# A change to a kernel

A Trainium2 kernel in raw Bass. Each change is traced through the code before it is run; then its result is given, and at the end why.

## The inputs

From the reference program:

~~~python
kernel_name = 'mk_gnn_resnorm_d4_gnn_r32_ae50f5'
~~~

The reference program's inputs, by name, type and shape:

~~~text
x: float32 [3125, 128]
src: int32 [100000]
dst: int32 [100000]
edge_type_500: int32 [100000]
L0_gnn_rel_emb: float32 [500, 128]
L0_gnn_W_neighbor: float32 [128, 128]
L0_gnn_loop_weight: float32 [128, 128]
L1_gnn_query_kernel: float32 [128, 128]
L1_gnn_query_bias: float32 [128]
L1_gnn_key_kernel: float32 [128, 128]
L1_gnn_key_bias: float32 [128]
L1_gnn_kernel: float32 [128, 128]
L1_gnn_bias: float32 [128]
L2_gnn_weight: float32 [128, 128]
L3_gnn_W1: float32 [128, 128]
L3_gnn_b1: float32 [128]
L3_gnn_W2: float32 [128, 128]
L3_gnn_b2: float32 [128]
~~~

## The kernel

This version passes the check below. Parts that the changes do not touch are left out, as marked.

~~~python
import concourse.bass as bass
from concourse import mybir
from contextlib import ExitStack
F32, BF16, F16, I32 = mybir.dt.float32, mybir.dt.bfloat16, mybir.dt.float16, mybir.dt.int32
ALU = mybir.AluOpType
ACT = mybir.ActivationFunctionType
AX = mybir.AxisListType
ds = bass.ds
N = 3125
E = 100000
D = 128
P = 128
NREL = 500
SB = -(-N // P)
TB = -(-NREL // P)
CW = 448
NC = -(-N // CW)
NP = NC * CW
# ... lines 19 to 31 left out
class Steps:
# ... lines 33 to 37 left out
    def done_here(self):
        self.n += 1
        self.eng.sem_inc(self.sem, 1)
# ... lines 41 to 45 left out
def hold(eng, sem, value, passed):
    eng.wait_ge(sem, value)
    eng.sem_inc(passed, 1)
class Mem:
    pass
def allocate(nc, ctx):
# ... lines 52 to 56 left out
    m.passed = ctx.enter_context(nc.semaphore("passed"))
    m.minus_half = sb("minus_half", [P, SB + NRB], F32)
    m.ps = ctx.enter_context(nc.psum_tensor("ps", [P, 8, 512], F32))
    m.bank = [m.ps[:, i, :] for i in range(8)]
    return m
def edge_tables(nc, m, src, dst, typ, base_d, t):
    with ExitStack() as ctx:
# ... lines 64 to 87 left out
        turned = ctx.enter_context(nc.semaphore("tables_turned"))
# ... lines 89 to 128 left out
        def _(v):
# ... lines 130 to 151 left out
            for j in range(14):
                k, h = j // 2, j % 2
                n = 4 * TG if h == 0 else 3 * TG
                v.wait_ge(turned, j + 1)
# ... lines 156 to 161 left out
            v.wait_ge(turned, 15)
# ... lines 163 to 166 left out
        def _(pe):
            pe.wait_ge(idr, 1)
            pe.wait_ge(ready, 1)
            for j in range(14):
# ... lines 171 to 173 left out
                for g in range(4 if h == 0 else 3):
                    last = nc.tensor.transpose(m.bank[j % 6][:, g * TG:(g + 1) * TG], fl[:, k, 4 * h + g, :],
                                               m.ident[0:TG, 0:TG])
                last.then_inc(turned, 1)
            nc.tensor.transpose(m.bank[7][0:1, 0:TG], worst[:, 0:1], m.ident[0:TG, 0:TG]).then_inc(turned, 1)
def count_edges(nc, m, t):
    with ExitStack() as ctx:
        sb = lambda name, shape, dt: ctx.enter_context(nc.sbuf_tensor(name, shape, dt))
        widths = (W * SB, W * TB, P, P)
        hot = [[sb(f"hot{k}{h}", [P, U, n], BF16) for h in range(2)] for k, n in enumerate(widths)]
        names = ("hot_ready mm_done bank_free src_added any_keys any_hot any_used any_summed any_copied").split()
        (hot_ready, mm_done, bank_free, src_added, any_keys, any_hot, any_used, any_summed, any_copied) = \
            (ctx.enter_context(nc.semaphore(n)) for n in names)
        block = ctx.enter_context(nc.Block())
# ... lines 188 to 193 stand in the diff
            v.sem_inc(src_added, 1)
            def one_hots(r, h, ready):
                for k in range(4):
                    n = widths[k]
                    last = v.tensor_tensor(hot[k][h][:, :, :],
                                           t.iota[:, 0:n].unsqueeze(1).to_broadcast([P, U, n]),
                                           t.key[k][:, ds(U * r, U)].unsqueeze(2).to_broadcast([P, U, n]),
                                           op=ALU.is_equal)
                last.then_inc(ready, 1)
            def add(r, h):
                _, base = nc.values_load_multi_w_load_instructions(
                    t.base[0:1, ds(U * r, U)], engines=(mybir.EngineType.DVE,), min_val=0, max_val=N - 1,
                    skip_runtime_bounds_check_because="minima of node numbers")
                for u in range(U):
# ... lines 208 to 227 left out
            with v.Else():
                FAR = 10000.0
                v.sem_inc(any_used, 2)
                with v.Fori(0, NW) as w:
# ... lines 232 to 248 left out
                    v.tensor_copy(t.rt[:, :, ds(w * W, W)],
                                  m.bank[1][:, 0:W * TB].rearrange("p (b d) -> p b d", d=W)).then_inc(any_copied, 1)
        @block.tensor
        def _(pe):
            bad = pe.value_load(t.bad[0:1, 0:1], min_val=0, max_val=1)
            with pe.If(bad == 0):
                with pe.Fori(0, NU // 2) as i:
                    for h in range(2):
                        r = 2 * i + h
                        pe.wait_ge(hot_ready, r + 1)
                        for u in range(U):
                            pe.wait_ge(bank_free, U * r + u + 1)
                            nc.tensor.matmul(m.bank[U * h + u][:, 0:W * SB], hot[2][h][:, u, :],
                                             hot[0][h][:, u, :], start=True, stop=True)
                            nc.tensor.matmul(m.bank[U * h + u][:, W * SB:W * (SB + TB)], hot[3][h][:, u, :],
# ... lines 264 to 270 stand in the diff
                            for u in range(U):
                                start, stop = first and h + u == 0, final and h == 1 and u == U - 1
                                nc.tensor.matmul(m.bank[0][:, 0:W * SB], hot[2][h][:, u, :],
                                                 hot[0][h][:, u, :], start=start, stop=stop)
                                last = nc.tensor.matmul(m.bank[1][:, 0:W * TB], hot[3][h][:, u, :],
                                                        hot[1][h][:, u, :], start=start, stop=stop)
                            last.then_inc(any_used, 1)
                    pair(0, True, False)
                    with pe.Fori(1, NU // 2 - 1) as i:
                        pair(i, False, False)
                    pair(NU // 2 - 1, False, True)
                    pe.sem_inc(any_summed, 1)
def chunk_rows(a, c):
    return a[ds(c * CW, CW), :].rearrange("(j p) f -> p j f", p=RB)
# ... lines 285 to 289 left out
def load_and_split(nc, m, tag, rows, scale, parts):
    with ExitStack() as ctx:
        x = ctx.enter_context(nc.sbuf_tensor(f"{tag}_split_x", [P, SB, D], F32))
        loaded = ctx.enter_context(nc.semaphore(f"{tag}_all_loaded"))
        step = ctx.enter_context(nc.semaphore(f"{tag}_split_step"))
# ... lines 295 to 299 left out
        def _(v):
            s = Steps(v, step)
            v.wait_ge(loaded, 16)
            if scale is not None:
                s.link(v.tensor_tensor(x[:, :, :], x[:, :, :], scale[:, :].unsqueeze(2).to_broadcast([P, SB, D]),
                                       op=ALU.mult))
            split3(v, s, [q[:, :, :] for q in parts], x[:, :, :])
def relation_sums(nc, m, t, rel, aggr_d):
    with ExitStack() as ctx:
        sb = lambda name, shape, dt: ctx.enter_context(nc.sbuf_tensor(name, shape, dt))
        x = sb("rel_x", [P, TB, D], F32)
        parts = [sb(f"rel_part{k}", [P, TB, D], BF16) for k in range(3)]
        out = sb("rel_out", [P, CW], F32)
        loaded = ctx.enter_context(nc.semaphore("rel_loaded"))
        zeroed = ctx.enter_context(nc.semaphore("rel_zeroed"))
        step = ctx.enter_context(nc.semaphore("rel_step"))
        split = ctx.enter_context(nc.semaphore("rel_split"))
# ... lines 317 to 336 stand in the diff
            split3(v, s, [q[:, :, :] for q in parts], x[:, :, :])
# ... lines 338 to 350 stand in the diff
                                                t.rt[:, b, ds(c * CW, CW)],
                                                start=k + b == 0, stop=k == 2 and b == TB - 1)
                last.then_inc(summed, 1)
def degrees(nc, m, deg_d):
    with ExitStack() as ctx:
        sb = lambda name, shape, dt: ctx.enter_context(nc.sbuf_tensor(name, shape, dt))
        ones = sb("deg_ones", [P, 1], BF16)
        row = sb("deg_row", [1, ND], F32)
        junk = sb("deg_junk", [P, NP], BF16)
        outdeg = sb("out_deg", [P, SB], F32)
        rowed = ctx.enter_context(nc.semaphore("deg_rowed"))
        oned = ctx.enter_context(nc.semaphore("deg_oned"))
        summed = ctx.enter_context(nc.semaphore("deg_summed"))
        stored = ctx.enter_context(nc.semaphore("deg_stored"))
# ... lines 365 to 369 left out
        def _(sp):
            sp.wait_ge(rowed, NC + 2)
# ... lines 372 to 379 left out
        def _(pe):
            pe.wait_ge(oned, 1)
            with pe.Fori(0, NC) as c:
# ... lines 383 to 400 left out
        def _(v):
            v.memset(ones[:, :], 1.0).then_inc(oned, 1)
            v.memset(row[:, :], 0.0).then_inc(rowed, 1)
            v.wait_ge(rowed, 1)
            with v.Fori(0, NC) as c:
# ... lines 406 to 414 left out
def layer_norm(v, s, m, y, o, st, mv, sd, normed, rooted, c):
# ... lines 416 to 421 left out
    last.then_inc(normed, 1)
    v.wait_ge(rooted, 2 * c + 2)
# ... lines 424 to 427 left out
def inverse_roots(pool, m, mv, sd, normed, rooted, c):
    pool.wait_ge(normed, c + 1)
    pool.tensor_tensor(sd[:, :], mv[:, :, 1], m.eps[0:RB, :], op=ALU.add).then_inc(rooted, 1)
    pool.wait_ge(rooted, 2 * c + 1)
    pool.tensor_tensor(sd[:, :], sd[:, :], m.minus_half[0:RB, 0:RPC], op=ALU.pow).then_inc(rooted, 1)
def store_rows(sp, out, o, c, stored):
    if out.shape[0] >= NP or not isinstance(c, int) or c < NC - 1:
        sp.dma_start(chunk_rows(out, c), o[:, :, :]).then_inc(stored, 16)
        return 16
    full = (N - c * CW) // RB
    at = c * CW + full * RB
    sp.dma_start(out[c * CW:at, :].rearrange("(j p) f -> p j f", p=RB), o[:, 0:full, :]).then_inc(stored, 16)
    sp.dma_start(out[at:N, :], o[0:N - at, full, :]).then_inc(stored, 16)
    return 32
def graph_conv(nc, m, tag, parts, weight, post, out, residual=None, bias=None, loop_weight=None, aggr_d=None,
               relu=False, norm=True):
    with ExitStack() as ctx:
        sb = lambda name, shape, dt: ctx.enter_context(nc.sbuf_tensor(f"{tag}_{name}", shape, dt))
        w = sb("w", [P, D], F32)
        wl = sb("wl", [P, D], F32)
        bb = sb("bias", [RB, D], F32)
        aggt = sb("aggt", [P, CW], F32)
        aggr = sb("aggr", [P, CW], F32)
        xr = sb("xr", [RB, RPC, D], F32)
        xt = sb("xt", [P, CW], F32)
        y = sb("y", [RB, RPC, D], F32)
        o = sb("o", [RB, RPC, D], F32)
        st = sb("st", [RB, RPC, 6], F32)
# ... lines 456 to 471 stand in the diff
            if bias is not None:
# ... lines 473 to 490 stand in the diff
                    for b in range(SB):
                        last = nc.tensor.matmul(bank_agg[:, 0:CW], parts[k][:, b, :], m.at[:, b, ds(c * CW, CW)],
                                                start=k + b == 0, stop=k == 2 and b == SB - 1)
                last.then_inc(summed, 1)
                if loop_weight is not None:
                    pe.wait_ge(rows_loaded, 16 * nl * (c + 1))
                    for j in range(RPC):
# ... lines 498 to 509 stand in the diff
                last.then_inc(mixed, 1)
        @block.scalar
        def _(act):
# ... lines 513 to 523 stand in the diff
            if norm:
                with pool.Fori(0, NC) as c:
# ... lines 526 to 539 stand in the diff
                if bias is not None:
                    s.link(v.tensor_tensor(y[:, :, :], y[:, :, :], bb[:, :].unsqueeze(1).to_broadcast(flat),
                                           op=ALU.add))
                if loop_weight is not None:
                    s.link(v.tensor_tensor(y[:, :, :], y[:, :, :],
                                           bank_loop[0:RB, :].rearrange("p (j f) -> p j f", f=D), op=ALU.add))
                if relu:
                    s.link(v.tensor_single_scalar(y[:, :, :], y[:, :, :], 0.0, op=ALU.max))
                if residual is not None:
                    v.wait_ge(rows_loaded, 16 * nl * (c + 1))
# ... lines 550 to 556 stand in the diff
                    v.tensor_copy(o[:, :, :], y[:, :, :]).then_inc(finished, 1)
                return s.n
            v.wait_ge(w_loaded, 16 * nw)
            n = 1 + (bias is not None) + (loop_weight is not None) + relu + (residual is not None) + \
                (RPC + 1 if norm else 0)
            with v.Fori(0, NC) as c:
                s = Steps(v, step, n * c)
                assert body(c, s) == n
HEADS = 8
HD = D // HEADS
NX = 6
KS = NX * HD
KM = KS + 3
Q_PIECES = (0, 1, 0, 1, 2, 0)
K_PIECES = (0, 0, 1, 1, 0, 2)
VW = 32
DG = 5
NDG = SB // DG
def add_loops(nc, m, tag, sign):
    with ExitStack() as ctx:
        block = ctx.enter_context(nc.Block())
        @block.vector
        def _(v):
            for b in range(SB):
                a = m.at[:, b, b * P:(b + 1) * P]
                v.tensor_tensor(a, a, m.identb[:, :], op=ALU.add if sign > 0 else ALU.subtract)
def turn_counts(nc, m, ad):
    with ExitStack() as ctx:
        rows = [ctx.enter_context(nc.sbuf_tensor(f"turn_rows{h}", [P, ND], BF16)) for h in range(2)]
# ... lines 586 to 591 stand in the diff
        def _(pe):
            with pe.Fori(0, SB) as i:
                for half, (lo, n) in enumerate(((0, first), (first, second))):
                    pe.wait_ge(evac[half], i)
                    for b in range(n):
                        last = nc.tensor.matmul(m.bank[4 * half + b // 4][:, (b % 4) * P:(b % 4 + 1) * P],
                                                m.at[:, lo + b, ds(i * P, P)], m.identb[:, :],
                                                start=True, stop=True)
                    last.then_inc(turned, 1)
        def copy_out(half, copy, wait, i, h):
            wait(turned, 2 * i + 1 + half)
            lo, n = ((0, first), (first, second))[half]
            full = n // 4
            copy(rows[h][:, lo * P:(lo + 4 * full) * P].rearrange("p (k n) -> p k n", n=512),
                 m.ps[:, 4 * half:4 * half + full, :], n % 4 == 0)
            if n % 4:
                copy(rows[h][:, (lo + 4 * full) * P:(lo + n) * P],
# ... lines 609 to 620 stand in the diff
                body(2 * k + 1, 1, k)
# ... lines 622 to 633 stand in the diff
                body(2 * k + 1, 1, k)
# ... lines 635 to 650 stand in the diff
        w = sb("w", [P, 3, D], F32)
        b2 = sb("b2", [P, 2], F32)
        xr = sb("xr", [RB, RPC, D], F32)
        xt = sb("xt", [P, CW], F32)
        qk = [sb(f"qk{k}", [P, CW], F32) for k in range(2)]
        pieces = [sb(f"pieces{k}", [P, 3, CW], BF16) for k in range(2)]
        vals = sb("vals", [RB, RPC, HEADS, VW], F32)
# ... lines 658 to 672 stand in the diff
                sp.dma_start(b2[:, k:k + 1], a.rearrange("(p a) -> p a", a=1)).then_inc(w_loaded, 16)
            sp.wait_ge(oned, 1)
            for h in range(HEADS):
                sp.dma_start(ks[KS:KM, h, :], onesb[:, :]).then_inc(padded, 16)
            for a in (qs, ks):
# ... lines 678 to 697 stand in the diff
                for j in range(RPC):
                    last = nc.tensor.transpose(m.bank[0][:, j * RB:(j + 1) * RB], xr[:, j, :], m.ident[0:RB, 0:RB])
# ... lines 700 to 727 stand in the diff
            v.memset(vals[:, :, :, HD + 1:VW], 0.0)
            v.memset(vals[:, :, :, HD:HD + 1], 1.0).then_inc(vset, 1)
# ... lines 730 to 744 stand in the diff
def score_maxima(nc, m, qs, ks):
    with ExitStack() as ctx:
        sb = lambda name, shape, dt: ctx.enter_context(nc.sbuf_tensor("max_" + name, shape, dt))
        HH = HEADS // 2
        mall = sb("mall", [P, SB, HEADS], F32)
        with ExitStack() as c2:
            sb2 = lambda name, shape, dt: c2.enter_context(nc.sbuf_tensor("max_" + name, shape, dt))
            kk = sb2("keys", [KS, HH, NP], BF16)
            q = [sb2(f"q{i}", [KS, HH, P], BF16) for i in range(2)]
            mask = sb2("mask", [P, NC, CW], BF16)
            junk = [sb2(f"junk{i}", [P, 4 - i, CW], BF16) for i in range(2)]
            mx = sb2("mx", [P, HH, 2], F32)
            names = "keys_loaded q_used scored maxed masked stepped".split()
            sems = {n: c2.enter_context(nc.semaphore("max_" + n)) for n in names}
            keys_loaded, q_used, scored, maxed, masked, stepped = (sems[n] for n in names)
            block = c2.enter_context(nc.Block())
            q_loaded = [c2.enter_context(nc.semaphore(f"max_q_loaded{i}")) for i in range(2)]
            banks = (slice(0, 4), slice(4, NC))
            per = 2 * HH
            @block.sync
            def _(sp):
# ... lines 766 to 776 stand in the diff
                    with sp.Fori(0, SB // 2) as i:
                        load(2 * i + 1, (at + 1) % 2, at + 2 * i)
                        load(2 * i + 2, at % 2, at + 2 * i + 1)
            @block.tensor
            def _(pe):
                for hh in range(2):
                    at = hh * SB
                    def scores(b, slot, uses):
                        r = at + b
                        pe.wait_ge(q_loaded[slot], 16 * uses)
                        for h in range(HH):
                            for part in range(2):
                                pe.wait_ge(maxed, per * r + 2 * h + part + 1)
                                for k in range(4 - part):
                                    last = nc.tensor.matmul(m.bank[4 * part + k][:, 0:CW], q[slot][:, h, :],
                                                            kk[:, h, (4 * part + k) * CW:(4 * part + k + 1) * CW],
                                                            start=True, stop=True)
                                last.then_inc(scored, 1)
                    pe.wait_ge(keys_loaded, 16 * (hh + 1))
                    scores(0, at % 2, at // 2 + 1)
                    with pe.Fori(0, SB // 2) as i:
                        scores(2 * i + 1, (at + 1) % 2, (at + 1) // 2 + 1 + i)
# ... lines 799 to 804 stand in the diff
                    at = hh * SB
                    with v.Fori(0, SB) as b:
                        r = at + b
                        v.tensor_single_scalar(mask[:, :, :],
                                               m.at[:, ds(b, 1), 0:NP].rearrange("p a (k n) -> p (a k) n", n=CW),
                                               1.0, op=ALU.min).then_inc(masked, 1)
                        v.wait_ge(masked, r + 1)
                        for h in range(HH):
                            for part in range(2):
                                v.wait_ge(scored, per * r + 2 * h + part + 1)
                                hold(v, maxed, per * r + 2 * h + part + 1, m.passed)
                                v.tensor_tensor_reduce(
                                    out=junk[part][:, :, :],
                                    in0=m.ps[:, banks[part], 0:CW], in1=mask[:, banks[part], :], scale=1.0, scalar=0.0, op0=ALU.mult, op1=ALU.max, accum_out=mx[:, h, part:part + 1])\
                                 .then_inc(maxed, 1)
# ... lines 820 to 826 stand in the diff
            rows = sb2("rows", [3 * HEADS, ND], BF16)
            step = c2.enter_context(nc.semaphore("neg_step"))
            split = c2.enter_context(nc.semaphore("neg_split"))
            turned = c2.enter_context(nc.semaphore("neg_turned"))
            rowed = c2.enter_context(nc.semaphore("neg_rowed"))
            stored = c2.enter_context(nc.semaphore("neg_stored"))
            block = c2.enter_context(nc.Block())
            @block.vector
            def _(v):
                s = Steps(v, step)
                s.link(v.tensor_single_scalar(mall[:, :, :], mall[:, :, :], -1.0, op=ALU.mult))
                split3(v, s, [pcs[:, :, k, :] for k in range(3)], mall[:, :, :])
                v.memset(rows[0:1, 0:1], 0.0).then_inc(split, 1)
                v.wait_ge(split, 1)
                v.wait_ge(turned, 1)
# ... lines 842 to 844 left out
            def _(pe):
                pe.wait_ge(split, 1)
# ... lines 847 to 849 left out
                last.then_inc(turned, 1)
# ... lines 851 to 856 left out
def attend(nc, m, x1, qs, ks, vd, ad, bias, out):
    with ExitStack() as ctx:
        sb = lambda name, shape, dt: ctx.enter_context(nc.sbuf_tensor("att_" + name, shape, dt))
        q = sb("q", [KM, HEADS, CW], BF16)
        k = [sb(f"k{i}", [KM, HEADS, P], BF16) for i in range(DG)]
        vv = [sb(f"v{i}", [P, HEADS, VW], F32) for i in range(DG)]
        a = [sb(f"a{i}", [P, CW], BF16) for i in range(DG)]
        e = [sb(f"e{i}", [P, 2, CW], F32) for i in range(2)]
        p = [sb(f"p{i}", [P, 2, CW], F32) for i in range(2)]
        acc = e[0]
        bb = sb("bias", [RB, D], F32)
        xr = sb("xr", [RB, RPC, D], F32)
        y = sb("y", [RB, RPC, D], F32)
        o = sb("o", [RB, RPC, D], F32)
        rden = sb("rden", [RB, 2, RPC, HEADS // 2], F32)
        st = sb("st", [RB, RPC, 6], F32)
# ... lines 873 to 882 stand in the diff
        PB = SB * HP
        E0, W0, S0 = 2, 2, DG * HP
# ... lines 885 to 891 stand in the diff
                        hold(sp, summed, HP * ((c * NDG + g) * DG + i + 1), m.passed)
                        row = (g * DG + i) * P
                        sp.dma_start(k[i][:, :, :], ks[:, :, ds(row, P)]).then_inc(slot_loaded[i], 16)
                        sp.dma_start(a[i][:, :], ad[ds(row, P), ds(c * CW, CW)]).then_inc(slot_loaded[i], 16)
                        sp.dma_start(vv[i][:, :, :], vd[ds(row, P), :].rearrange("p (h w) -> p h w", w=VW))\
# ... lines 897 to 912 stand in the diff
                    pe.wait_ge(exped, n - 1 + E0)
                    for z in range(2):
                        last = nc.tensor.matmul(m.bank[2 * (h % 2) + z][:, 0:CW], k[i][:, 2 * h + z, :],
                                                q[:, 2 * h + z, :], start=True, stop=True)
                    last.then_inc(scored, 1)
                def sums(n, i, h, start, stop):
                    pe.wait_ge(weighed, n + 1 + W0)
                    for z in range(2):
                        head = 2 * h + z
                        at = VW * (head % 4)
                        last = nc.tensor.matmul(m.bank[4 + head // 4][at:at + VW, 0:CW],
                                                vv[i][:, head, :], p[h % 2][:, z, :], start=start, stop=stop)
                    last.then_inc(summed, 1)
                def group(g, first, final):
# ... lines 927 to 943 left out
                        last = nc.tensor.transpose(m.bank[6 + z][0:RB, j * P:(j + 1) * P],
                                                   acc[:, z, j * RB:(j + 1) * RB], m.ident[:, :])
                last.then_inc(turned, 1)
        @block.scalar
        def _(act):
            act.sem_inc(exped, E0)
            with act.Fori(0, NC) as c:
                with act.Fori(0, SB) as d:
                    for h in range(HP):
                        n = (c * SB + d) * HP + h
                        act.wait_ge(scored, n + 1)
                        act.wait_ge(weighed, n - 1 + W0)
                        nc.scalar.activation(e[h % 2][:, :, :], m.ps[:, 2 * (h % 2):2 * (h % 2) + 2, 0:CW],
# ... lines 957 to 962 stand in the diff
            with v.Fori(0, NC) as c:
                with v.Fori(0, NDG) as g:
                    for i in range(DG):
                        v.wait_ge(slot_loaded[i], 48 * (c * NDG + g + 1))
                        for h in range(HP):
                            n = ((c * NDG + g) * DG + i) * HP + h
                            v.wait_ge(exped, n + 1 + E0)
                            v.wait_ge(summed, n - 1 + S0)
                            v.scalar_tensor_tensor(p[h % 2][:, :, :], e[h % 2][:, :, :], 1.0,
                                                   a[i][:, :].unsqueeze(1).to_broadcast([P, 2, CW]),
                                                   op0=ALU.min, op1=ALU.mult).then_inc(weighed, 1)
                s = Steps(v, step, (6 + RPC + 1) * c)
# ... lines 975 to 981 stand in the diff
                s.wait()
                half = D // 2
                for z in range(2):
                    s.done(v.tensor_tensor(y[:, :, z * half:(z + 1) * half].rearrange("p j (h f) -> p j h f", f=HD),
                                           sums[z][:, :, :, 0:HD],
                                           rden[:, z, :, :].unsqueeze(3).to_broadcast([RB, RPC, HEADS // 2, HD]),
                                           op=ALU.mult))
                v.wait_ge(x_loaded, 16 * (c + 1))
# ... lines 990 to 996 stand in the diff
    with ExitStack() as ctx:
        zeros = ctx.enter_context(nc.sbuf_tensor("pad_zeros", [ND - N, D], F32))
        zeroed = ctx.enter_context(nc.semaphore("pad_zeroed"))
        stored = ctx.enter_context(nc.semaphore("pad_stored"))
        block = ctx.enter_context(nc.Block())
        @block.vector
        def _(v):
            v.memset(zeros[:, :], 0.0).then_inc(zeroed, 1)
        @block.sync
        def _(sp):
            sp.dma_start(x_pad[0:N, :], x).then_inc(stored, 16)
            sp.wait_ge(zeroed, 1)
            sp.dma_start(x_pad[N:ND, :], zeros[:, :]).then_inc(stored, 16)
# ... lines 1010 to 1078 left out
~~~

## The check

Each version is built for the chip and then run in the instruction-level simulator with its race detector on. The run must end, and the outputs must be finite and agree with the reference within bounds. A version can fail by a data race, a semaphore race, a deadlock, NaN or inf, wrong values, a read of memory that it has not written, or a refusal by the build. The simulator fills memory that was never written with NaN and refuses most reads of bytes that still belong to an earlier tile.

## Change 1, to the kernel above

~~~diff
--- before.py
+++ after.py
@@ -188,6 +188,7 @@
         NW = -(-N // W)
         @block.vector
         def _(v):
+            v.sem_inc(any_copied, 1)
             v.memset(m.at[:, :, :].bitcast(F32), 0.0).then_inc(bank_free, 2 * U - 1)
             v.memset(t.rt[:, :, :].bitcast(F32), 0.0).then_inc(bank_free, 1)
             v.wait_ge(bank_free, 2 * U)
@@ -264,7 +265,7 @@
                                              hot[1][h][:, u, :], start=True, stop=True).then_inc(mm_done, 1)
             with pe.Else():
                 with pe.Fori(0, NW) as w:
-                    pe.wait_ge(any_copied, w)
+                    pe.wait_ge(any_copied, 1 + w)
                     def pair(i, first, final):
                         for h in range(2):
                             pe.wait_ge(any_hot, NU * w + 2 * i + h + 1)
@@ -317,20 +318,24 @@
         summed = ctx.enter_context(nc.semaphore("rel_summed"))
         copied = ctx.enter_context(nc.semaphore("rel_copied"))
         stored = ctx.enter_context(nc.semaphore("rel_stored"))
+        out_free = ctx.enter_context(nc.semaphore("rel_out_free"))
         block = ctx.enter_context(nc.Block())
         full = NREL // P
         @block.sync
         def _(sp):
+            sp.sem_inc(out_free, 1)
             sp.wait_ge(zeroed, 1)
             sp.dma_start(x[:, 0:full, :], rel[0:full * P, :].rearrange("(b p) f -> p b f", p=P))\
               .then_inc(loaded, 16)
             sp.dma_start(x[0:NREL - full * P, full, :], rel[full * P:NREL, :]).then_inc(loaded, 16)
             with sp.Fori(0, NC) as c:
-                hold(sp, copied, c + 1, m.passed)
+                hold(sp, copied, 1 + c + 1, m.passed)
                 sp.dma_start(aggr_d[:, ds(c * CW, CW)], out[:, :]).then_inc(stored, 16)
-            sp.wait_ge(stored, 16 * NC)
+                hold(sp, stored, 16 * (c + 1), m.passed)
+                sp.sem_inc(out_free, 1)
         @block.vector
         def _(v):
+            v.sem_inc(copied, 1)
             s = Steps(v, step)
             v.memset(x[:, :, :], 0.0).then_inc(zeroed, 1)
             v.wait_ge(loaded, 32)
@@ -338,13 +343,13 @@
             v.memset(out[:, 0:1], 0.0).then_inc(split, 1)
             with v.Fori(0, NC) as c:
                 v.wait_ge(summed, c + 1)
-                v.wait_ge(stored, 16 * c)
+                v.wait_ge(out_free, c + 1)
                 v.tensor_copy(out[:, :], m.bank[0][:, 0:CW]).then_inc(copied, 1)
         @block.tensor
         def _(pe):
             pe.wait_ge(split, 1)
             with pe.Fori(0, NC) as c:
-                pe.wait_ge(copied, c)
+                pe.wait_ge(copied, 1 + c)
                 for k in range(3):
                     for b in range(TB):
                         last = nc.tensor.matmul(m.bank[0][:, 0:CW], parts[k][:, b, :],
@@ -456,16 +461,17 @@
         mv = sb("mv", [RB, RPC, 2], F32)
         sd = sb("sd", [RB, RPC], F32)
         names = ("w_loaded rows_loaded rows_used summed aggt_ready turned xt_ready mixed step "
-                 "normed rooted finished stored").split()
+                 "normed rooted finished stored out_free").split()
         sems = {n: ctx.enter_context(nc.semaphore(f"{tag}_{n}")) for n in names}
         (w_loaded, rows_loaded, rows_used, summed, aggt_ready, turned, xt_ready, mixed, step,
-         normed, rooted, finished, stored) = (sems[n] for n in names)
+         normed, rooted, finished, stored, out_free) = (sems[n] for n in names)
         block = ctx.enter_context(nc.Block())
         nw = 1 + (bias is not None) + (loop_weight is not None)
         nl = (residual is not None) + (aggr_d is not None)
         bank_agg, bank_t, bank_rows, bank_loop = m.bank[0:4]
         @block.sync
         def _(sp):
+            sp.sem_inc(out_free, 1)
             sp.dma_start(w[:, :], weight).then_inc(w_loaded, 16)
             if loop_weight is not None:
                 sp.dma_start(wl[:, :], loop_weight).then_inc(w_loaded, 16)
@@ -473,18 +479,21 @@
                 sp.dma_start(bb[:, :], bias.unsqueeze(0).to_broadcast([RB, D])).then_inc(w_loaded, 16)
             def body(c):
                 if nl:
-                    hold(sp, rows_used, c, m.passed)
+                    hold(sp, rows_used, 1 + c, m.passed)
                 if residual is not None:
                     sp.dma_start(xr[:, :, :], chunk_rows(residual, c)).then_inc(rows_loaded, 16)
                 if aggr_d is not None:
                     sp.dma_start(aggr[:, :], aggr_d[:, ds(c * CW, CW)]).then_inc(rows_loaded, 16)
-                hold(sp, finished, c + 1, m.passed)
-                return store_rows(sp, out, o, c, stored)
+                hold(sp, finished, 1 + c + 1, m.passed)
+                n = store_rows(sp, out, o, c, stored)
+                sp.wait_ge(stored, 16 * c + n)
+                sp.sem_inc(out_free, 1)
             with sp.Fori(0, NC - 1) as c:
                 body(c)
-            sp.wait_ge(stored, 16 * (NC - 1) + body(NC - 1))
+            body(NC - 1)
         @block.tensor
         def _(pe):
+            pe.sem_inc(mixed, 1)
             pe.wait_ge(w_loaded, 16 * nw)
             with pe.Fori(0, NC) as c:
                 for k in range(3):
@@ -498,12 +507,12 @@
                         last = nc.tensor.transpose(bank_t[:, j * RB:(j + 1) * RB], xr[:, j, :], m.ident[0:RB, 0:RB])
                     last.then_inc(turned, 1)
                     pe.wait_ge(xt_ready, c + 1)
-                    pe.wait_ge(finished, c)
+                    pe.wait_ge(finished, 1 + c)
                     for j in range(RPC):
                         nc.tensor.matmul(bank_loop[0:RB, j * D:(j + 1) * D], xt[:, j * RB:(j + 1) * RB], wl[:, :],
                                          start=True, stop=True)
                 pe.wait_ge(aggt_ready, c + 1)
-                pe.wait_ge(finished, c)
+                pe.wait_ge(finished, 1 + c)
                 for j in range(RPC):
                     last = nc.tensor.matmul(bank_rows[0:RB, j * D:(j + 1) * D], aggt[:, j * RB:(j + 1) * RB],
                                             w[:, :], start=True, stop=True)
@@ -513,11 +522,11 @@
             with act.Fori(0, NC) as c:
                 if aggr_d is None:
                     act.wait_ge(summed, c + 1)
-                    act.wait_ge(mixed, c)
+                    act.wait_ge(mixed, 1 + c)
                     nc.scalar.activation(aggt[:, :], bank_agg[:, 0:CW], ACT.Copy).then_inc(aggt_ready, 1)
                 if loop_weight is not None:
                     act.wait_ge(turned, c + 1)
-                    act.wait_ge(mixed, c)
+                    act.wait_ge(mixed, 1 + c)
                     nc.scalar.activation(xt[:, :], bank_t[:, 0:CW], ACT.Copy).then_inc(xt_ready, 1)
         @block.gpsimd
         def _(pool):
@@ -526,14 +535,16 @@
                     inverse_roots(pool, m, mv, sd, normed, rooted, c)
         @block.vector
         def _(v):
+            v.sem_inc(finished, 1)
+            v.sem_inc(rows_used, 1)
             flat = [RB, RPC, D]
             def body(c, s):
                 if aggr_d is not None:
                     v.wait_ge(summed, c + 1)
                     v.wait_ge(rows_loaded, 16 * nl * (c + 1))
-                    v.wait_ge(mixed, c)
+                    v.wait_ge(mixed, 1 + c)
                     v.tensor_tensor(aggt[:, :], aggr[:, :], bank_agg[:, 0:CW], op=ALU.add).then_inc(aggt_ready, 1)
-                v.wait_ge(mixed, c + 1)
+                v.wait_ge(mixed, 1 + c + 1)
                 rows = bank_rows[0:RB, :].rearrange("p (j f) -> p j f", f=D)
                 s.link(v.tensor_tensor(y[:, :, :], rows, post[:, ds(c * RPC, RPC)].unsqueeze(2).to_broadcast(flat),
                                        op=ALU.mult))
@@ -550,7 +561,7 @@
                     s.link(v.tensor_tensor(y[:, :, :], y[:, :, :], xr[:, :, :], op=ALU.add))
                 if nl:
                     v.sem_inc(rows_used, 1)
-                v.wait_ge(stored, 16 * c)
+                v.wait_ge(out_free, c + 1)
                 if norm:
                     layer_norm(v, s, m, y, o, st, mv, sd, normed, rooted, c).then_inc(finished, 1)
                 else:
@@ -586,6 +597,7 @@
         turned = ctx.enter_context(nc.semaphore("turn_turned"))
         evac = [ctx.enter_context(nc.semaphore(f"turn_evac{h}")) for h in range(2)]
         stored = [ctx.enter_context(nc.semaphore(f"turn_stored{h}")) for h in range(2)]
+        rows_free = [ctx.enter_context(nc.semaphore(f"turn_rows_free{h}")) for h in range(2)]
         block = ctx.enter_context(nc.Block())
         first, second = 16, SB - 16
         @block.tensor
@@ -609,12 +621,13 @@
                      m.ps[:, 4 * half + full, 0:(n % 4) * P], True)
         @block.scalar
         def _(act):
+            act.sem_inc(evac[0], 1)
             def copy(out, in_, last):
                 ins = nc.scalar.activation(out, in_, ACT.Copy)
                 if last:
                     ins.then_inc(evac[0], 1)
             def body(i, h, uses):
-                act.wait_ge(stored[h], 16 * uses)
+                act.wait_ge(rows_free[h], uses + 1)
                 copy_out(0, copy, act.wait_ge, i, h)
             body(0, 0, 0)
             with act.Fori(0, SB // 2) as k:
@@ -622,12 +635,13 @@
                 body(2 * k + 2, 0, k + 1)
         @block.vector
         def _(v):
+            v.sem_inc(evac[1], 1)
             def copy(out, in_, last):
                 ins = v.tensor_copy(out, in_)
                 if last:
                     ins.then_inc(evac[1], 1)
             def body(i, h, uses):
-                v.wait_ge(stored[h], 16 * uses)
+                v.wait_ge(rows_free[h], uses + 1)
                 copy_out(1, copy, v.wait_ge, i, h)
             body(0, 0, 0)
             with v.Fori(0, SB // 2) as k:
@@ -635,16 +649,18 @@
                 body(2 * k + 2, 0, k + 1)
         @block.sync
         def _(sp):
-            def body(i, h):
-                hold(sp, evac[0], i + 1, m.passed)
-                hold(sp, evac[1], i + 1, m.passed)
+            sp.sem_inc(rows_free[0], 1)
+            sp.sem_inc(rows_free[1], 1)
+            def body(i, h, uses):
+                hold(sp, evac[0], 1 + i + 1, m.passed)
+                hold(sp, evac[1], 1 + i + 1, m.passed)
                 sp.dma_start(ad[ds(i * P, P), :], rows[h][:, 0:NP]).then_inc(stored[h], 16)
-            body(0, 0)
+                hold(sp, stored[h], 16 * uses, m.passed)
+                sp.sem_inc(rows_free[h], 1)
+            body(0, 0, 1)
             with sp.Fori(0, SB // 2) as k:
-                body(2 * k + 1, 1)
-                body(2 * k + 2, 0)
-            sp.wait_ge(stored[0], 16 * (SB // 2 + 1))
-            sp.wait_ge(stored[1], 16 * (SB // 2))
+                body(2 * k + 1, 1, k + 1)
+                body(2 * k + 2, 0, k + 2)
 def project(nc, m, x1, wq, bq, wk, bk, wv, qs, ks, vd):
     with ExitStack() as ctx:
         sb = lambda name, shape, dt: ctx.enter_context(nc.sbuf_tensor("prj_" + name, shape, dt))
@@ -658,15 +674,16 @@
         onesb = sb("onesb", [3, ND], BF16)
         zeros = sb("zeros", [P, HEADS, ND - NP], BF16)
         zerov = sb("zerov", [ND - NP, HEADS * VW], F32)
-        names = "w_loaded rows_loaded turned xt_ready made relued step split valued stored vset oned padded".split()
+        names = "w_loaded rows_loaded turned xt_ready made relued step split valued stored vset oned padded out_free".split()
         sems = {n: ctx.enter_context(nc.semaphore("prj_" + n)) for n in names}
         w_loaded, rows_loaded, turned, xt_ready, made, relued, step, split, valued, stored, vset, oned, \
-            padded = \
+            padded, out_free = \
             (sems[n] for n in names)
         block = ctx.enter_context(nc.Block())
         per = 2 * NX + 1
         @block.sync
         def _(sp):
+            sp.sem_inc(out_free, 1)
             for k, a in enumerate((wq, wk, wv)):
                 sp.dma_start(w[:, k, :], a).then_inc(w_loaded, 16)
             for k, a in enumerate((bq, bk)):
@@ -678,20 +695,23 @@
                 sp.dma_start(a[0:KS, :, NP:ND], zeros[0:KS, :, :]).then_inc(padded, 16)
             sp.dma_start(vd[NP:ND, :], zerov[:, :]).then_inc(padded, 16)
             with sp.Fori(0, NC) as c:
-                hold(sp, turned, c, m.passed)
+                hold(sp, turned, 1 + c, m.passed)
                 sp.dma_start(xr[:, :, :], chunk_rows(x1, c)).then_inc(rows_loaded, 16)
-                hold(sp, valued, c + 1, m.passed)
+                hold(sp, valued, 1 + c + 1, m.passed)
                 sp.dma_start(vd[ds(c * CW, CW), :].rearrange("(j p) f -> p j f", p=RB),
                              vals[:, :, :, :].rearrange("p j h w -> p j (h w)")).then_inc(stored, 16)
-                hold(sp, split, 2 * (c + 1), m.passed)
+                hold(sp, split, 1 + 2 * (c + 1), m.passed)
                 for k, (pcs, a) in enumerate(((Q_PIECES, qs), (K_PIECES, ks))):
                     for g in range(NX):
                         sp.dma_start(a[g * HD:(g + 1) * HD, :, ds(c * CW, CW)].rearrange("r h n -> h r n"),
                                      pieces[k][:, pcs[g], :]).then_inc(stored, 16)
-            sp.wait_ge(stored, 16 * per * NC)
+                hold(sp, stored, 16 * per * (c + 1), m.passed)
+                sp.sem_inc(out_free, 1)
             sp.wait_ge(padded, 16 * (3 + HEADS))
         @block.tensor
         def _(pe):
+            pe.sem_inc(turned, 1)
+            pe.sem_inc(made, 1)
             pe.wait_ge(w_loaded, 80)
             with pe.Fori(0, NC) as c:
                 pe.wait_ge(rows_loaded, 16 * (c + 1))
@@ -700,28 +720,31 @@
                 last.then_inc(turned, 1)
                 pe.wait_ge(xt_ready, c + 1)
                 for k in range(2):
-                    pe.wait_ge(relued, 2 * c)
+                    pe.wait_ge(relued, 1 + 2 * c)
                     nc.tensor.matmul(m.bank[1 + k][:, 0:CW], w[:, k, :], xt[:, :], start=True, stop=True)\
                       .then_inc(made, 1)
-                pe.wait_ge(valued, c)
+                pe.wait_ge(valued, 1 + c)
                 for j in range(RPC):
                     last = nc.tensor.matmul(m.bank[3][0:RB, j * D:(j + 1) * D], xt[:, j * RB:(j + 1) * RB],
                                             w[:, 2, :], start=True, stop=True)
                 last.then_inc(made, 1)
         @block.scalar
         def _(act):
+            act.sem_inc(relued, 1)
             act.wait_ge(w_loaded, 80)
             with act.Fori(0, NC) as c:
-                act.wait_ge(turned, c + 1)
-                act.wait_ge(made, 3 * c)
+                act.wait_ge(turned, 1 + c + 1)
+                act.wait_ge(made, 1 + 3 * c)
                 nc.scalar.activation(xt[:, :], m.bank[0][:, 0:CW], ACT.Copy).then_inc(xt_ready, 1)
-                act.wait_ge(split, 2 * c)
+                act.wait_ge(split, 1 + 2 * c)
                 for k in range(2):
-                    act.wait_ge(made, 3 * c + k + 1)
+                    act.wait_ge(made, 1 + 3 * c + k + 1)
                     nc.scalar.activation(qk[k][:, :], m.bank[1 + k][:, 0:CW], ACT.Relu, bias=b2[:, k:k + 1])\
                       .then_inc(relued, 1)
         @block.vector
         def _(v):
+            v.sem_inc(valued, 1)
+            v.sem_inc(split, 1)
             v.memset(zeros[:, :, :], 0.0)
             v.memset(zerov[:, :], 0.0)
             v.memset(onesb[:, :], 1.0).then_inc(oned, 1)
@@ -730,15 +753,15 @@
             v.wait_ge(vset, 1)
             with v.Fori(0, NC) as c:
                 s = Steps(v, step, 6 * c)
-                v.wait_ge(stored, 16 * per * c)
+                v.wait_ge(out_free, c + 1)
                 for k in range(2):
-                    v.wait_ge(relued, 2 * c + k + 1)
+                    v.wait_ge(relued, 1 + 2 * c + k + 1)
                     s.link(v.tensor_copy(pieces[k][:, 0, :], qk[k][:, :]))
                     s.link(v.tensor_tensor(qk[k][:, :], qk[k][:, :], pieces[k][:, 0, :], op=ALU.subtract))
                     s.link(v.tensor_copy(pieces[k][:, 1, :], qk[k][:, :]))
                     v.tensor_tensor(pieces[k][:, 2, :], qk[k][:, :], pieces[k][:, 1, :], op=ALU.subtract)\
                      .then_inc(split, 1)
-                v.wait_ge(made, 3 * c + 3)
+                v.wait_ge(made, 1 + 3 * c + 3)
                 v.tensor_copy(vals[:, :, :, 0:HD],
                               m.bank[3][0:RB, :].rearrange("p (j h f) -> p j h f", j=RPC, h=HEADS))\
                  .then_inc(valued, 1)
@@ -766,11 +789,11 @@
                 for hh in range(2):
                     at = hh * SB
                     if hh:
-                        sp.wait_ge(q_used, SB)
+                        sp.wait_ge(q_used, SB + 1)
                     sp.dma_start(kk[:, :, :], ks[0:KS, hh * HH:(hh + 1) * HH, 0:NP]).then_inc(keys_loaded, 16)
                     def load(b, slot, used):
                         if used is not None:
-                            hold(sp, q_used, used, m.passed)
+                            hold(sp, q_used, used + 1, m.passed)
                         sp.dma_start(q[slot][:, :, :], qs[0:KS, hh * HH:(hh + 1) * HH, ds(b * P, P)])\
                           .then_inc(q_loaded[slot], 16)
                     load(0, at % 2, None if hh == 0 else at - 1)
@@ -799,6 +822,7 @@
                         scores(2 * i + 2, at % 2, (at + 2) // 2 + 1 + i)
             @block.vector
             def _(v):
+                v.sem_inc(q_used, 1)
                 v.memset(mx[:, :, :], 0.0).then_inc(maxed, 2)
                 v.wait_ge(maxed, 2)
                 for hh in range(2):
@@ -820,7 +844,7 @@
                         v.wait_ge(maxed, per * (r + 1) + 2)
                         v.tensor_tensor(mall[:, ds(b, 1), hh * HH:(hh + 1) * HH].rearrange("p a h -> p (a h)"),
                                         mx[:, :, 0], mx[:, :, 1], op=ALU.max).then_inc(q_used, 1)
-                        v.wait_ge(q_used, r + 1)
+                        v.wait_ge(q_used, r + 2)
         with ExitStack() as c2:
             sb2 = lambda name, shape, dt: c2.enter_context(nc.sbuf_tensor("neg_" + name, shape, dt))
             pcs = sb2("pieces", [P, SB, 3, HEADS], BF16)
@@ -873,10 +897,10 @@
         mv = sb("mv", [RB, RPC, 2], F32)
         sd = sb("sd", [RB, RPC], F32)
         names = ("b_loaded q_loaded x_loaded scored exped weighed summed acc_ready turned step "
-                 "normed rooted finished stored").split()
+                 "normed rooted finished stored out_free").split()
         sems = {n: ctx.enter_context(nc.semaphore("att_" + n)) for n in names}
         (b_loaded, q_loaded, x_loaded, scored, exped, weighed, summed, acc_ready, turned, step,
-         normed, rooted, finished, stored) = (sems[n] for n in names)
+         normed, rooted, finished, stored, out_free) = (sems[n] for n in names)
         slot_loaded = [ctx.enter_context(nc.semaphore(f"att_slot{i}")) for i in range(DG)]
         block = ctx.enter_context(nc.Block())
         HP = HEADS // 2
@@ -885,7 +909,7 @@
         @block.sync
         def _(sp):
             with sp.Fori(0, NC) as c:
-                hold(sp, turned, c, m.passed)
+                hold(sp, turned, 1 + c, m.passed)
                 sp.dma_start(q[:, :, :], qs[:, :, ds(c * CW, CW)]).then_inc(q_loaded, 16)
                 with sp.Fori(0, NDG) as g:
                     for i in range(DG):
@@ -897,16 +921,19 @@
                           .then_inc(slot_loaded[i], 16)
         @block.gpsimd
         def _(pool):
+            pool.sem_inc(out_free, 1)
             pool.dma_start(bb[:, :], bias.unsqueeze(0).to_broadcast([RB, D])).then_inc(b_loaded, 16)
             with pool.Fori(0, NC) as c:
-                hold(pool, finished, c, m.passed)
+                hold(pool, finished, 1 + c, m.passed)
                 pool.dma_start(xr[:, :, :], chunk_rows(x1, c)).then_inc(x_loaded, 16)
                 inverse_roots(pool, m, mv, sd, normed, rooted, c)
-                hold(pool, finished, c + 1, m.passed)
+                hold(pool, finished, 1 + c + 1, m.passed)
                 pool.dma_start(chunk_rows(out, c), o[:, :, :]).then_inc(stored, 16)
-            pool.wait_ge(stored, 16 * NC)
+                hold(pool, stored, 16 * (c + 1), m.passed)
+                pool.sem_inc(out_free, 1)
         @block.tensor
         def _(pe):
+            pe.sem_inc(turned, 1)
             with pe.Fori(0, NC) as c:
                 pe.wait_ge(q_loaded, 16 * (c + 1))
                 def scores(n, i, h):
@@ -957,6 +984,7 @@
                                              ACT.Exp).then_inc(exped, 1)
         @block.vector
         def _(v):
+            v.sem_inc(finished, 1)
             v.sem_inc(weighed, W0)
             v.sem_inc(summed, S0)
             v.wait_ge(b_loaded, 16)
@@ -975,7 +1003,7 @@
                 v.wait_ge(summed, PB * (c + 1) + S0)
                 v.wait_ge(weighed, PB * (c + 1) + W0)
                 v.tensor_copy(acc[:, :, :], m.ps[:, 4:6, 0:CW]).then_inc(acc_ready, 1)
-                v.wait_ge(turned, c + 1)
+                v.wait_ge(turned, 1 + c + 1)
                 sums = [m.bank[6 + z][0:RB, :].rearrange("p (j h w) -> p j h w", j=RPC, w=VW) for z in range(2)]
                 for z in range(2):
                     s.done(v.reciprocal(rden[:, z, :, :], sums[z][:, :, :, HD]))
@@ -990,7 +1018,7 @@
                 s.link(v.tensor_tensor(xr[:, :, :], xr[:, :, :], bb[:, :].unsqueeze(1).to_broadcast([RB, RPC, D]),
                                        op=ALU.add))
                 s.link(v.tensor_tensor(y[:, :, :], y[:, :, :], xr[:, :, :], op=ALU.add))
-                v.wait_ge(stored, 16 * c)
+                v.wait_ge(out_free, c + 1)
                 layer_norm(v, s, m, y, o, st, mv, sd, normed, rooted, c).then_inc(finished, 1)
                 assert s.n == 6 + RPC + 1
 def pad_input(nc, m, x, x_pad, states):
~~~

### Trace

1. Hunks in order.
- count_edges: `v.sem_inc(any_copied, 1)` at the start; PE waits `1 + w`.
- relation_sums: new semaphore `out_free`; `copied` starts at 1; SP waits for its own store and then raises `out_free`; the waits on `copied` move up by one.
- graph_conv: new `out_free`; `mixed`, `finished` and `rows_used` start at 1; SP waits for each store.
- turn_counts: new `rows_free[2]`; `evac[0]` is started at 1 by ScalarE and `evac[1]` at 1 by VectorE; SP holds `evac` at `1 + i + 1` and `stored[h]` at `16 * uses`.
- project: new `out_free`; `turned`, `made`, `relued`, `valued` and `split` start at 1.
- score_maxima: `q_used` starts at 1.
- attend: new `out_free`; `turned` and `finished` start at 1.
No tensor, shape or bank changes. The pattern is a credit: one early increment, with every wait on that semaphore raised by one.

2. The rule for each hunk: every wait on a semaphore that gained a credit must gain one too, or it opens one trip early. Each semaphore is checked over all its printed waits.

3. count_edges. `any_copied` is waited on by PE at `1 + w`. At w = 0 the credit meets it; at w = 1 it takes the copy of w = 0, `.then_inc(any_copied, 1)`, to make 2. Part of VectorE's Else branch is left out, so a wait there cannot be read. The printed wait is consistent.

4. relation_sums, NC = 7. `copied` is 1 + copies. SP at c = 0 waits for 2, one copy; at c = 6 for 8, seven copies. PE waits `1 + c`: at c = 1 it needs 2, so bank 0 has been read before it is overwritten. `out_free` is 1 at first; VectorE at c = 0 needs 1, and at c = 1 needs 2, which SP raises after `hold(sp, stored, 16 * (c + 1), m.passed)`, that is, once the full 16 has arrived. The Trainium skill states that only the full 16 means all data landed. The chain closes, and the last trip still waits for its store before the block ends.

5. graph_conv. `finished`: PE's two waits are `1 + c`, SP's is `1 + c + 1`. `mixed`: ScalarE `1 + c` twice, VectorE `1 + c` and `1 + c + 1`. `rows_used`: SP `1 + c`, with VectorE adding one per trip. At c = 3, SP needs `rows_used` 4 = credit plus trips 0, 1, 2. Does the last store, which may issue two DMAs, break the count? `n` is 32 there, so the wait is 16*6 + 32 = 128, both DMAs in full; for c < 6 it is 16*c + 16. With `out.shape[0] >= NP`, the last is 112. Closed by `sp.wait_ge(stored, 16 * c + n)`.
When `nl` is 0, the credit on `rows_used` is simply never waited on.

6. turn_counts, SB = 25, first = 16, second = 9. Increments of `evac[0]`: the ScalarE credit, then one per copy; of `evac[1]`: the VectorE credit, then one per last copy. Waits: SP at i = 0 needs 2, one copy; at i = 24 needs 26, all 25. `rows_free[0]`: 1 at first, then SP adds one per store from slot 0; `body(2 * k + 2, 0, k + 1)` waits `k + 2`, which SP reaches after the store of uses k + 1. `rows_free[1]`: at k = 0 the wait is 1, the credit; at k = 1 it is 2. SP's totals are `stored[0]` 16*13 at k = 11 and `stored[1]` 16*12, as the removed final waits had them. These parts hold.

7. Is there another wait on `evac`? The tensor block, which lies between two hunks and is not in the diff, reads `pe.wait_ge(evac[half], i)`. It is unchanged. With the credit, `evac[half]` is 1 + copies done.
- i = 0: waits for 0, passes. PE writes half 0 to banks 0 to 3 (16 matmuls) and half 1 to banks 4 to 6 (9 matmuls).
- i = 1, half 0: waits for 1. The credit from `act.sem_inc(evac[0], 1)` meets it with no copy done. PE then writes banks 0 to 3 again.
- i = 1, half 1: waits for 1, met by `v.sem_inc(evac[1], 1)`; banks 4 to 6 are overwritten.
- i = 12: waits for 12 = credit + 11 copies, so the copy of trip 11, the twelfth, may be outstanding.
- i = 24: waits for 24, 23 copies; the copy of trip 23 may be outstanding.

8. Does anything else order PE's trip 1 after ScalarE's copy of trip 0? PE's only waits in that loop are the `evac` ones; both operands, `m.at` and `m.identb`, are only read. ScalarE waits `turned >= 2 * i + 1 + half`, that is 1 for trip 0, which orders the copy after PE's write of trip 0 but not PE's next write after the copy. The SP holds act on the row stores and return only to ScalarE and VectorE through `rows_free`. So nothing orders `m.ps[:, 4 * half:4 * half + full, :]` being read in trip 0 against the matmuls of trip 1 into the same banks.

9. Is the overlap real in time as well? By the Trainium skill's ScalarE page an ACTIVATE takes 186 ns + 0.833 ns per element; half 0 copies 2048 elements per partition, about 1.9 µs. After raising `turned` for half 0, PE has 9 matmuls of 128 columns left, around 0.5 to 1 µs, before bank 0 is written again. The matmul would reach bank 0 while the copy is running. The Trainium skill's PSUM page makes a TensorE write against a ScalarE read in one bank and quadrant a collision. VectorE's half is open in the same way.

10. Could this show as a deadlock or a semaphore race first? The wait is too easy, not too hard, so nothing stalls; increments of `evac[0]` all come from ScalarE and those of `evac[1]` from VectorE, with the credit ahead of the copies. It is a plain memory race.

11. project. `turned` SP `1 + c`, ScalarE `1 + c + 1`; `made` ScalarE `1 + 3 * c` and `1 + 3 * c + k + 1`, VectorE `1 + 3 * c + 3`; `relued` PE `1 + 2 * c`, VectorE `1 + 2 * c + k + 1`; `valued` PE `1 + c`, SP `1 + c + 1`; `split` SP `1 + 2 * (c + 1)`, ScalarE `1 + 2 * c`. All moved. `per` = 13 DMAs per trip match 16 * per * (c + 1).

12. score_maxima. `q_used`: SP `SB + 1` and `used + 1`, VectorE `r + 2`; PE does not wait on it in the printed lines. Consistent.

13. attend. `turned`: SP `1 + c`, VectorE `1 + c + 1`. `finished`: GpSimd `1 + c` and `1 + c + 1`. `out_free` follows the store's full count. Some PE lines are left out and cannot be checked.

14. Weighing. The one certain fault printed is the unshifted `pe.wait_ge(evac[half], i)` in turn_counts: from trip 1 on, PE may overwrite banks 0 to 6 while ScalarE and VectorE still read the previous trip. It holds on every schedule as missing order, and the race detector should report it before wrong counts reach an output. All other printed credits are matched. Forecast: a data race in PSUM.

Verdict before the run: it fails with a data race (chance of passing: 3 in 100).

### Result

The version failed with a data race.

~~~text
PsumBankConflict: PSUM bank conflict (core 0): PE WRITE(ps) and the earlier Activation READ(ps) both use PSUM bank 0, partitions 0-31, and nothing orders them: the earlier instruction is Activation instruction #33 and engine PE is only synchronized with Activation instructions through #32.
Prior Instruction I-1976 : ACT Activation wait:S[turn_turned]>=1 out=[dt.bfloat16@turn_rows0_set:[[3200, 128], [1, 2048]]] in=[dt.float32@ps_set:[[4096, 128], [1, 2048]], 0, 1, 0] func=ActivationFunctionType.Copy  update:S[turn_evac0]++1
Current Instruction I-1799 :  PE Matmult out=[dt.float32@ps_set:[[4096, 128], [1, 128]]] in=[dt.bfloat16@identb_set:[[128, 128], [1, 128]], dt.bfloat16@at_set:R[PE_tmp_1797][[80000, 128], [1, 128]]] start_tensor_calc=True stop_tensor_calc=True tile_size=(128, 128) tile_position=(0, 0) 
~~~

## Trying a fix

Step 7 of the trace found it: `pe.wait_ge(evac[half], i)` did not move with the credits. The message's wait `turn_turned>=1` marks ScalarE's copy of trip 0, instruction #33, and PE, synchronized only through #32, writes bank 0 again. The repair must make trip i need the credit plus i copies, for both halves.

~~~diff
--- before.py
+++ after.py
@@ -605,5 +605,5 @@
             with pe.Fori(0, SB) as i:
                 for half, (lo, n) in enumerate(((0, first), (first, second))):
-                    pe.wait_ge(evac[half], i)
+                    pe.wait_ge(evac[half], 1 + i)
                     for b in range(n):
                         last = nc.tensor.matmul(m.bank[4 * half + b // 4][:, (b % 4) * P:(b % 4 + 1) * P],
~~~

With `1 + i`, trip 0 passes on the credit and trip 1 needs one finished copy of each half, so banks 0 to 6 are read before they are rewritten. At i = 24 PE needs 25, the credit plus 24 copies, which are reached, so no stall follows. The other printed waits were raised. The remaining risk is a later race that this one hid, or a wait in a left-out line. Chance of passing: 84 in 100.

The patched version passed the check.

The pass confirms that `1 + i` restores the order that the credits had removed, on both halves, in the simulator alone: the patched version was not run on a chip. The patch cures the fault. Trip i again waits for i finished copies, as before the change, so it adds no more order than the buffers need and gives up neither a credit nor any part of the change. No printed line shows another wait to mend.

## Why change 1 failed

The deciding rule comes from the code: an early increment must be added to every wait on that semaphore that still has to prove as many completions as before. Before the change no credit existed, so in `pe.wait_ge(evac[half], i)` the value 1 meant one copy done, and this wait alone kept PE off the banks still being read.

A chip could be harmed too. The Trainium skill's PSUM page says a TensorE write against a ScalarE read in one bank and quadrant raises an error and mostly gives the reader wrong data. Bank 0 is copied first and may be read out before PE returns to it, so step 9 is too firm there, but a warm PE can catch up with the copy in a later bank (not run).

The trace in hindsight. The forecast was right, by the real cause. Step 7 decided it, by reading the tensor block between two hunks; its counts for trips 12 and 24, one copy short each, hold. Step 3 rested partly on left-out lines, and step 13 left some PE lines unchecked. The failing run settles the bank conflict on ScalarE's half; VectorE's half, open by the same line, is not named in the message. The pass of the patched version settles, for the simulator and the branches it ran only, that no other credit opened a fault; the one printed wait on `any_copied` stands in the Else branch, taken only when `bad` is not 0.

To carry over. When a change gives a semaphore an early credit and raises its waits by one, list every wait on that semaphore in the whole function, including lines between the hunks, and check that the first reuse of each buffer still needs as many real completions as before the change.
